# A change to a kernel

A Trainium2 kernel in raw Bass. Each change is traced through the code before it is run; then its result is given, and at the end why.

## The inputs

From the reference program:

~~~python
kernel_name = 'mk_lm_tower_d2_tok_ids768_r4_9e1ddc'
~~~

The reference program's inputs, by name, type and shape:

~~~text
x: int32 [8, 256]
L0_tok_quantum_params: float32 [8000, 3, 6, 2]
L0_tok_post_w: float32 [192, 6]
L0_tok_post_b: float32 [192]
L0_attn_wqkv_r: float32 [48, 144]
L0_attn_wqkv_i: float32 [48, 144]
L0_attn_wqkv_j: float32 [48, 144]
L0_attn_wqkv_k: float32 [48, 144]
L0_attn_wp_r: float32 [48, 48]
L0_attn_wp_i: float32 [48, 48]
L0_attn_wp_j: float32 [48, 48]
L0_attn_wp_k: float32 [48, 48]
L0_attn_bp: float32 [192]
L0_ffn_fc1_w: float32 [768, 192]
L0_ffn_fc1_b: float32 [768]
L0_ffn_fc2_w: float32 [192, 768]
L0_ffn_fc2_b: float32 [192]
L0_ffn_gate_pair: float32 [6, 2, 192]
L0_ffn_atom_in_w: float32 [5, 768, 192]
L0_ffn_atom_in_b: float32 [5, 768]
L0_ffn_atom_out_w: float32 [5, 192, 768]
L0_ffn_atom_out_b: float32 [5, 192]
L0_ffn_balance_bias: float32 [6, 2]
L1_ffn_router_w: float32 [192, 8]
L1_ffn_w_gate: float32 [8, 192, 192]
L1_ffn_w_up: float32 [8, 192, 192]
L1_ffn_w_down: float32 [8, 192, 192]
L1_ffn_ws_gate: float32 [192, 768]
L1_ffn_ws_up: float32 [192, 768]
L1_ffn_ws_down: float32 [768, 192]
L1_ffn_sg_w: float32 [192, 1]
L1_ffn_sg_b: float32 [1]
~~~

## The kernel

This version passes the check below. Parts that the changes do not touch are left out, as marked.

~~~python
import math
from contextlib import ExitStack
import numpy as np
import concourse.bass as bass
from concourse import mybir
from concourse.alu_op_type import AluOpType as ALU
F32 = mybir.dt.float32
F32R = mybir.dt.float32r
I32 = mybir.dt.int32
ACT = mybir.ActivationFunctionType
AX = mybir.AxisListType
P = 128
B, SEQ, D = 8, 256, 192
TPB = SEQ // P
NT = B * TPB
DA, DB = P, D - P
NQ, NL = 6, 3
# ... lines 18 to 27 left out
def angle(layer, rz, q0=0, n=NQ):
    at = (2 * layer + rz) * NQ + q0
# ... lines 30 to 32 left out
        self.eng, self.sem, self.n = eng, sem, 0
# ... lines 34 to 43 left out
def statistics_on_vector(eng, link, sem, buf, stage):
# ... lines 45 to 53 left out
    link(eng.reciprocal(rstd[:, :], rstd[:, :]))
    link(eng.scalar_tensor_tensor(nmr[:, :], mv[:, :, 0], -1.0, rstd[:, :], ALU.mult, ALU.mult))
# ... lines 56 to 61 stand in the diff
    theta, red, sn, cs = buf["theta"], buf["red"], buf["sn"], buf["cs"]
    R, ZM, XP, W, U, M = buf["R"], buf["ZM"], buf["XP"], buf["W"], buf["U"], buf["M"]
    E, PP, TZ, G, OZ, OX, evp = buf["E"], buf["PP"], buf["TZ"], buf["G"], buf["OZ"], buf["OX"], buf["evp"]
# ... lines 65 to 140 left out
    def dot(o, pairs, g=0):
# ... lines 142 to 238 left out
    v.tensor_tensor(evp[:, :, 0:NQ].rearrange("p t q -> p q t"), OZ[:, :, :], OX[:, :, :],
                    ALU.subtract).then_inc(sem["ev_ready"], 1)
NH, HD, NC = 8, 24, 4
QD = HD // NC
NU = NC + 1
HG = 4
# ... lines 245 to 299 stand in the diff
                eng.transpose(misc[:, P * t:P * t + P], buf["xn"][:, b % 2, t, 0:DA], ident[:, :])
# ... lines 301 to 317 stand in the diff
            for hh in range(2):
                for t in range(TPB):
                    at = P * (2 * hh + t)
                    ins = eng.transpose(misc[:, at:at + P], OTs[:, (2 * k + hh) % 4, P * t:P * t + P], ident[:, :])
        elif kind == "max":
            eng.wait_ge(sem["mx_done"], 4 * NH * (b + 1))
            for t in range(TPB):
                ins = eng.transpose(misc[0:NC * NH, P * t:P * t + P], buf["mx"][:, b % 2, t, :], ident[:, :])
        elif kind == "ot":
            eng.wait_ge(sem["o_ready"], 4 * (b + 1))
            for t in range(TPB):
                eng.transpose(misc[:, P * t:P * t + P], buf["o"][:, t, 0:DA], ident[:, :])
            for t in range(TPB):
# ... lines 331 to 445 stand in the diff
        if n >= 4:
# ... lines 447 to 471 stand in the diff
            eng.wait_ge(sem["misc_full"], use[("x", b - 2)] + 1)
        for t in range(TPB):
            k = TPB * b + t
            ins = eng.tensor_scalar(buf["xn"][:, b % 2, t, :], H[:, k, :], buf["rstd"][:, k:k + 1], buf["nmr"][:, k:k + 1],
                                    ALU.mult, ALU.add)
            if t < TPB - 1:
                link(ins)
# ... lines 479 to 578 stand in the diff
SPLIT = (True, False, True)
HI_BASE = (0, 2 * NG, 3 * NG)
def transposed_on_vector(eng, link, sem, buf, ps, k):
    H, xn = buf["H"], buf[f"xn{k}"]
    for t in range(NT):
        eng.tensor_scalar(xn[:, t, :], H[:, t, :], buf["rstd"][:, t:t + 1], buf["nmr"][:, t:t + 1],
                          ALU.mult, ALU.add).then_inc(sem["xt_xn"], 1)
    if SPLIT[k]:
        xa, xb = buf[f"xa{k}"], buf[f"xb{k}"]
        for g in range(NG):
            cols, bank = slice(GW * g, GW * g + GW), 2 * (g % 2)
            eng.wait_ge(sem["xt_hi"], HI_BASE[k] + 2 * (g + 1))
            eng.tensor_tensor(xa[:, 1, cols], ps[:, bank, :], xa[:, 0, cols].bitcast(F32), ALU.subtract).then_inc(sem["xt_lo"], 1)
            eng.tensor_tensor(xb[DB:P, cols], ps[0:DB, bank + 1, :], xb[0:DB, cols].bitcast(F32), ALU.subtract).then_inc(sem["xt_free"], 1)
# ... lines 593 to 603 left out
def transposed_on_scalar(eng, sem, buf, ps, k):
    for g in range(NG):
        cols, bank = slice(GW * g, GW * g + GW), 2 * (g % 2)
        eng.wait_ge(sem["xt_full"], NG * k + g + 1)
        if SPLIT[k]:
            eng.activation(buf[f"xa{k}"][:, 0, cols], ps[:, bank, :], ACT.Copy).then_inc(sem["xt_hi"], 1)
            eng.activation(buf[f"xb{k}"][0:DB, cols], ps[0:DB, bank + 1, :], ACT.Copy).then_inc(sem["xt_hi"], 1)
        else:
            eng.activation(buf["xtA"][:, cols], ps[:, bank, :], ACT.Copy).then_inc(sem["xt_hi"], 1)
            eng.activation(buf["xtB"][:, cols], ps[0:DB, bank + 1, :], ACT.Copy).then_inc(sem["xt_free"], 1)
def x_ready(eng, sem, k, g):
    eng.wait_ge(sem["xt_free"], NG * k + g + 1)
# ... lines 616 to 627 stand in the diff
        eng.dma_start(dst[DB * half:DB * half + DB, 1, :], src[DA:D, :]).then_inc(sem, 16)
HF = 768
MF = HF // P
NCLS, NA = 6, 5
NCT = B * NCLS
LEFT = 3
# ... lines 634 to 640 stand in the diff
    eng.dma_start(buf["gp"][0:NCT, :, :], io["gate_pair"]).then_inc(sem["gate_in"], 16)
    eng.dma_start(buf["bal"][0:NCT, :], io["balance"]).then_inc(sem["gate_in"], 16)
    eng.dma_start(buf["aob"][0:NCT, :, :], io["atom_out_b"]).then_inc(sem["aob_in"], 16)
    eng.dma_start(buf["ain"][:, :, 0, :], io["atom_in"][:, 0:DA, :].rearrange("a p h -> p a h")).then_inc(sem["ain_in"], 16)
    eng.dma_start(buf["ain"][0:DB + 1, :, 1, :], io["atom_in"][:, DA:D + 1, :].rearrange("a p h -> p a h")).then_inc(sem["ain_in"], 16)
    eng.dma_start(buf["aout"][:, :, :, :], io["atom_out"].rearrange("a (m p) d -> p a m d", p=P)).then_inc(sem["aout_in"], 16)
    eng.dma_start(buf["b2"][:, :], io["fc2_b"].partition_broadcast(P)).then_inc(sem["b2_in"], 16)
    for b in range(B):
        eng.dma_start(buf["hc"][NCLS * b:NCLS * b + NCLS, :], buf["H"][0:NCLS, TPB * b, :]).then_inc(sem["hc_in"], 16)
    for b in range(B):
        eng.wait_ge(sem["xt_xn"], TPB * b + 1)
        eng.dma_start(buf["xc"][NCLS * b:NCLS * b + NCLS, :], buf["xn0"][0:NCLS, TPB * b, :]).then_inc(sem["xc_in"], 16)
    eng.wait_ge(sem["cls_done"], 1)
    eng.wait_ge(sem["f0_add"], NT)
    for b in range(B):
        eng.dma_start(buf["H"][0:NCLS, TPB * b, :], buf["hc"][NCLS * b:NCLS * b + NCLS, :]).then_inc(sem["h2_in"], 16)
def ffn0_on_gpsimd(eng, link, sem, buf):
    W, wf = buf["w1"], buf["w1f"]
    eng.wait_ge(sem["w1_in"], 48)
    link(eng.tensor_copy(W[:, 0:4:2, :], wf[:, :, :]))
    eng.tensor_tensor(W[:, 1:4:2, :], wf[:, :, :], W[:, 0:4:2, :].bitcast(F32), ALU.subtract).then_inc(sem["w1_ready"], 1)
# ... lines 662 to 664 left out
    eng.wait_ge(sem["hc_in"], 16 * B)
    for t in range(0, NT, 2):
        eng.wait_ge(sem["xt_xn"], t + 2)
        tiles = buf["H"][:, t:t + 2, :]
        eng.tensor_tensor(tiles, tiles, buf["b2"][:, :].unsqueeze(1).broadcast_to([P, 2, D]), ALU.add).then_inc(sem["b2_added"], 1)
# ... lines 670 to 725 left out
def ffn0_on_scalar(eng, sem, buf, ps):
# ... lines 727 to 730 left out
    eng.activation(buf["ge"][0:NCT, :], buf["gl"][0:NCT, :], ACT.Exp).then_inc(sem["gate_exp"], 1)
# ... lines 732 to 742 left out
    eng.activation(buf["xct"][:, 0, :], ps[:, 0, 0:NCT], ACT.Copy).then_inc(sem["xct_ready"], 1)
    eng.activation(buf["xct"][0:DB, 1, :], ps[0:DB, 0, 64:64 + NCT], ACT.Copy).then_inc(sem["xct_ready"], 1)
    gelus(1)
    eng.wait_ge(sem["mh_zero"], 1)
    for a in range(NA):
        eng.wait_ge(sem["atom_full"], a + 1)
        first, n = (2 * a, 2) if a < LEFT else (a - LEFT, 3)
        for k in range(n):
            cls = first + (k if a < LEFT else 2 * k)
            dst = LEFT + cls % 2 if a < LEFT else cls // 2
            src = ps[:, 1 + a % 2, 0:24 * MF].rearrange("p (m j) -> p m j", j=24)[:, :, k:k + (B - 1) * n + 1:n]
            out = buf["mh"][:, dst, :, :].rearrange("p m (b c) -> p m b c", c=NCLS)[:, :, :, cls]
            eng.activation(out, src, ACT.Gelu).then_inc(sem["atom_act"], 1)
# ... lines 756 to 762 stand in the diff
    C = slice(0, NCT)
    eng.wait_ge(sem["xc_in"], 16 * B)
    eng.wait_ge(sem["gate_in"], 32)
    link(eng.tensor_tensor(gq[C, 0:2, :], gp[C, :, :], xc[C, :].unsqueeze(1).broadcast_to([NCT, 2, D]), ALU.mult))
    link(eng.tensor_tensor(gq[C, 2:4, :], gp[C, :, :], gp[C, :, :], ALU.mult))
    link(eng.tensor_tensor(gq[C, 4, :], xc[C, :], xc[C, :], ALU.mult))
    eng.reduce_sum(gs[C, 0:5], gq[C, :, :], AX.X).then_inc(sem["gate_sq"], 1)
# ... lines 770 to 775 left out
    eng.tensor_scalar(gl[C, :], gl[C, :], gr[C, 0:1], None, ALU.subtract).then_inc(sem["gate_shift"], 1)
# ... lines 777 to 794 left out
    eng.wait_ge(sem["hc_in"], 16 * B)
# ... lines 796 to 798 left out
    eng.scalar_tensor_tensor(buf["hc"][C, :], cand[C, 1, :], gr[C, 1:2], buf["hc"][C, :], ALU.mult, ALU.add).then_inc(sem["cls_done"], 1)
# ... lines 800 to 802 left out
def attn1_on_tensor(eng, sem, buf, ps):
    A, Bm, xn, ident = buf["xtA"], buf["xtB"], buf["xn1"], buf["ident"]
    transposed_on_tensor(eng, sem, buf, ps, 1)
    def scores(b):
# ... lines 807 to 809 left out
        for t, (at, w) in enumerate(((0, P), (P, 2 * P))):
            rows, cols = slice(SEQ * b + P * t, SEQ * b + P * t + P), slice(SEQ * b, SEQ * b + w)
# ... lines 812 to 838 left out
        for t, (at, w) in enumerate(((0, P), (P, 2 * P))):
# ... lines 840 to 875 left out
MR, MA = NE * HE // P, HALL // P
RW = NE + 2
LOROW = 32
NGATE = NE + 1
WC = HF // 2
# ... lines 881 to 890 left out
def ffn1_on_gpsimd(eng, link, sem, buf, io):
# ... lines 892 to 897 left out
        eng.affine_select(out=tile, in_=tile, compare_op=ALU.is_ge, fill=-1e9, base=0, pattern=[[-1, P]],
                          channel_multiplier=1).then_inc(sem["mask_ready"], 1)
# ... lines 900 to 903 left out
    for n in range(NWC):
        eng.wait_ge(sem[f"wgu_in{n % 2}"], 48 * (n // 2 + 1))
        cols, wf, W = slice(WC * n, WC * n + WC), buf["wgf"][:, n % 2, :, :], buf["wgu"]
# ... lines 907 to 919 left out
def ffn1_on_tensor(eng, sem, buf, ps):
    W, wd, hid, ident = buf["wgu"], buf["wd"], buf["hid1"], buf["ident"]
# ... lines 922 to 925 left out
        ins = five(eng, ps[:, 4, RW * t:RW * t + RW], [buf["wr"][:, s, :] for s in range(4)], buf["xa2"], buf["xb2"],
                   slice(P * t, P * t + P), False)
    ins.then_inc(sem["router_psum"], 1)
    def gate_up(g, m):
        n = MA * g + m
        cols = slice(GW * g, GW * g + GW)
# ... lines 932 to 975 left out
def ffn1_on_scalar(eng, sem, buf, ps):
# ... lines 977 to 979 left out
    for k in range(NG):
        rows = slice(0, NGATE)
        cols = slice(GW * k, GW * k + GW)
# ... lines 983 to 985 left out
    for g in range(NG):
        for m in range(MA):
# ... lines 988 to 992 left out
            if m <= MR:
# ... lines 994 to 998 left out
                dst = buf["gb"][:, m % 2, :] if m < MR else buf["gbs"][:, :]
                eng.activation(dst, ps[:, 4 + k % 2, :], ACT.Copy).then_inc(sem["f1_gb"], 1)
def ffn1_on_vector(eng, link, sem, buf, ps):
    statistics_on_vector(eng, link, sem, buf, 3)
    transposed_on_vector(eng, link, sem, buf, ps, 2)
    rl, mx, ga, cmp, rk = (buf[n] for n in ("rl", "rmx", "ga", "cmp", "rk"))
    eng.wait_ge(sem["router_psum"], 1)
    eng.wait_ge(sem["sgb_in"], 16)
    R = ps[:, 4, 0:NT * RW].rearrange("p (t r) -> p t r", r=RW)
    link(eng.reduce_max(mx[:, :], R[:, :, 0:NE], AX.X))
    link(eng.tensor_tensor(rl[:, :, 0:NE], R[:, :, 0:NE], mx[:, :].unsqueeze(2).broadcast_to([P, NT, NE]), ALU.subtract))
    eng.tensor_scalar(rl[:, :, NE], R[:, :, NE], buf["sgb"][:, 0:1], -1.0, ALU.add, ALU.mult).then_inc(sem["router_shift"], 1)
# ... lines 1011 to 1026 left out
    eng.tensor_tensor(ga[:, :, 0:NE], rk[:, :, :], mx[:, :].unsqueeze(2).broadcast_to([P, NT, NE]), ALU.mult).then_inc(sem["gates_ready"], 1)
    def product(n):
# ... lines 1029 to 1032 left out
        eng.tensor_tensor(buf["prod"][:, n % 2, :], ps[:, 2 + n % 2, :], buf["sg"][:, n % 2, :], ALU.mult).then_inc(sem["f1_prod"], 1)
    for k in range(NG):
        eng.wait_ge(sem["gt_hi"], k + 1)
        rows, cols = slice(0, NGATE), slice(GW * k, GW * k + GW)
        eng.tensor_tensor(buf["gt"][LOROW:LOROW + NGATE, cols], ps[rows, 6 + k % 2, :], buf["gt"][rows, cols].bitcast(F32),
                          ALU.subtract).then_inc(sem["gt_done"], 1)
# ... lines 1039 to 1044 left out
            h = buf["H"][:, n, :]
            eng.tensor_tensor(h, ps[:, 6 + n % 2, 0:D], h, ALU.add).then_inc(sem["f1_add"], 1)
# ... lines 1047 to 1053 stand in the diff
        "mh_zero", "xct_ones", "xct_psum", "xct_ready", "atom_full", "atom_act", "cand_full", "cls_done", "h2_in",
        "gate_sq", "gate_root", "gate_shift", "gate_exp", "f0_full", "f0_act", "f0_out", "f0_add",
# ... lines 1056 to 1074 left out
def embedding_on_scalar(eng, sem, buf, ps):
# ... lines 1076 to 1078 left out
    for c in range(4):
        eng.wait_ge(sem["evt_psum"], 4)
        eng.activation(buf["evt"][:, c, :], ps[:, 0, P * c:P * c + P], ACT.Copy).then_inc(sem["evt_ready"], 1)
    for i in range(8):
        eng.wait_ge(sem["emb_psum"], i + 1)
        eng.activation(buf["H"][:, 2 * i:2 * i + 2, :].rearrange("p t d -> p (t d)"), ps[:, 1 + i % 4, 0:2 * D],
                       ACT.Copy).then_inc(sem["h_ready"], 1)
def program(nc, io, out):
    ctx = ExitStack()
    with ctx:
# ... lines 1089 to 1095 stand in the diff
                                ):
            alloc(ctx, buf, name, shape, dt)
        first = ctx.enter_context(ExitStack())
        for name, shape, dt in (("wqkv", [P, 4, NQKV], F32R), ("wp", [P, 2, D], F32), ("wps", [P, 2, D], F32),
                                ("bp", [P, D], F32), ("vsign", [P, NC, NC], F32)):
            alloc(first, buf, name, shape, dt)
        with ExitStack() as scope:
            for name, shape in (("theta", [P, NT, NANG]), ("red", [P, 2, NANG, NT]), ("sn", [P, NANG, NT]),
# ... lines 1104 to 1106 left out
                                ("TZ", [P, 4, NT]), ("G", [P, 48, NT]), ("OZ", [P, NQ, NT]), ("OX", [P, NQ, NT]),
                                ("evp", [P, NT, EVW]), ("evt", [P, 4, P]), ("pw", [P, 4, D]),
                                ("wf", [P, 2, NQKV]), ("wsg", [P, 2, NQKV])):
# ... lines 1110 to 1117 stand in the diff
                                    ("xn", [P, 2, TPB, D], F32), ("xa", [P, 2, SEQ], F32R), ("xb", [P, SEQ], F32R)):
                alloc(scope, buf, name, shape, dt)
# ... lines 1120 to 1130 left out
        for name, shape, dt in (("wgu", [P, 4, 2 * HALL], F32R), ("wd", [P, MA, D], F32), ("sel", [P, MR + 1, P], F32R),
                                ("wgf", [P, 2, 2, WC], F32), ("wrf", [P, 2, RW], F32), ("wr", [P, 4, RW], F32R),
                                ("sgb", [P, 1], F32), ("mask", [P, SCW], F32), ("gt", [P, NT * P], F32R)):
# ... lines 1134 to 1147 left out
        ps = ctx.enter_context(nc.psum_tensor("ps", [P, 8, NBANK], F32))
        block = ctx.enter_context(nc.Block())
        @block.sync
        def _(eng):
# ... lines 1152 to 1156 left out
            for dst, name in ((buf["wp"], "wp"), (buf["wps"], "wp_sign")):
                eng.dma_start(dst[:, 0, :], io[name][0:DA, :]).then_inc(sem["wp_in"], 16)
                eng.dma_start(dst[0:DB, 1, :], io[name][DA:D, :]).then_inc(sem["wp_in"], 16)
# ... lines 1160 to 1171 left out
        def _(eng):
# ... lines 1173 to 1182 left out
            W, wf = buf["wqkv"], buf["wf"]
# ... lines 1184 to 1186 left out
            eng.tensor_tensor(W[:, 1:4:2, :], wf[:, :, :], W[:, 0:4:2, :].bitcast(F32), ALU.subtract).then_inc(sem["wqkv_ready"], 1)
            eng.wait_ge(sem["wp_in"], 64)
            link(eng.tensor_tensor(buf["wp"][:, 0, :], buf["wp"][:, 0, :], buf["wps"][:, 0, :], ALU.mult))
            eng.tensor_tensor(buf["wp"][0:DB, 1, :], buf["wp"][0:DB, 1, :], buf["wps"][0:DB, 1, :], ALU.mult).then_inc(sem["wp_ready"], 1)
            eng.wait_ge(sem["wqkv_ready"], 1)
            eng.wait_ge(sem["h_ready"], 8)
            for s in range(2):
# ... lines 1194 to 1201 stand in the diff
                eng.wait_ge(sem["xn_ready"], b + 1)
                tiles = buf["H"][:, TPB * b:TPB * b + TPB, :]
                eng.tensor_tensor(tiles, tiles, buf["bp"][:, :].unsqueeze(1).broadcast_to([P, TPB, D]), ALU.add).then_inc(sem["bp_added"], 1)
            ffn0_on_gpsimd(eng, link, sem, buf)
            ffn1_on_gpsimd(eng, link, sem, buf, io)
        @block.scalar
        def _(eng):
# ... lines 1209 to 1215 stand in the diff
            attn1_on_scalar(eng, sem, buf, ps)
            root_on_scalar(eng, sem, buf, 3)
            ffn1_on_scalar(eng, sem, buf, ps)
        @block.vector
        def _(eng):
            link = Chain(eng, sem["dve_step"])
            circuit_on_vector(eng, link, sem, buf)
# ... lines 1223 to 1229 stand in the diff
            ffn1_on_vector(eng, link, sem, buf, ps)
        @block.tensor
# ... lines 1232 to 1238 stand in the diff
def quaternion_layout(parts):
    return np.concatenate([np.concatenate([parts[r ^ c] for c in range(NC)], 1) for r in range(NC)], 0)
def arrange(inputs):
    a = {}
    get = lambda n: np.asarray(inputs[n])
# ... lines 1244 to 1247 left out
    sign = np.repeat(np.repeat(np.array(LSIGN, np.float32), D // NC, 0), 3 * D // NC, 1)
    w = np.zeros((D, NQKV), np.float32)
    s = np.zeros((D, NQKV), np.float32)
    for u in range(NU):
# ... lines 1252 to 1258 stand in the diff
    s[:, 2 * NU * P:] = sign[:, 2 * D:]
    a["wqkv"], a["wqkv_sign"] = w, s
    a["wp"] = quaternion_layout([get(f"L0_attn_wp_{c}") for c in "rijk"])
# ... lines 1262 to 1296 left out
~~~

## The check

Each version is built for the chip and then run in the instruction-level simulator with its race detector on. The run must end, and the outputs must be finite and agree with the reference within bounds. A version can fail by a data race, a semaphore race, a deadlock, NaN or inf, wrong values, a read of memory that it has not written, or a refusal by the build. The simulator fills memory that was never written with NaN and refuses most reads of bytes that still belong to an earlier tile. The race detector takes semaphore waits and drains, with what follows from them, as order. Queue order serves between TensorE's matmuls and transposes, except in the row-tile case below; on another engine it does not order a compute instruction's write after an earlier compute instruction's read, whatever the distance. It also counts as data races, when nothing orders them, two engines on one PSUM bank and 32-partition quadrant, reads included; two matmuls from different row tiles of one tiling mode into one bank and quadrant; and two Pool instructions in which different Q7 cores both read or both write the same 16 partitions, the cores being counted from each operand's start partition. A wait on an engine's compute instruction covers its earlier compute instructions. Most reads of SBUF or PSUM bytes last written under another tensor's name are refused, padding included.

## Change 1, to the kernel above

~~~diff
--- before.py
+++ after.py
@@ -56,6 +56,12 @@
 def root_on_scalar(eng, sem, buf, stage):
     eng.wait_ge(sem["var_ready"], stage + 1)
     eng.activation(buf["rstd"][:, :], buf["rstd"][:, :], ACT.Sqrt).then_inc(sem["std_ready"], 1)
+def five(eng, out, w, xa, xb, cols, stationary_is_weight):
+    pairs = [(w[0], xa[:, 0, cols]), (w[1], xa[:, 0, cols]), (w[0], xa[:, 1, cols]), (w[2], xb[:, cols]), (w[3], xb[:, cols])]
+    for n, (ww, xx) in enumerate(pairs):
+        a, b = (ww, xx) if stationary_is_weight else (xx, ww)
+        ins = eng.matmul(out, a, b, start=n == 0, stop=n == 4)
+    return ins
 def circuit_on_vector(eng, link, sem, buf):
     v = eng
     T16 = NT
@@ -245,55 +251,53 @@
 SROW = 3 * 32 + HD
 BIAS_ROWS = 2
 VBLK = 32
-VPAD = P - VBLK
 QSIGN = [[1, -1, -1, -1], [1, 1, -1, 1], [1, 1, 1, -1], [1, -1, 1, 1]]
 VSIGN = [[1, 1, 1, 1], [1, -1, 1, -1], [1, -1, -1, 1], [1, 1, -1, -1]]
 LSIGN = [[1, 1, 1, 1], [-1, 1, -1, 1], [-1, 1, 1, -1], [-1, -1, 1, 1]]
 NQKV = 2 * NU * P + D
-BANK_MAX, BANK_EXP, BANK_AV, BANK_MISC = 0, 2, 6, 7
+BANK_MAX, BANK_EXP, BANK_AV, BANK_MISC = 0, 2, 5, 6
+NEXP = 3
+VSLOT = 4
+LEAD_X, LEAD_U, LEAD_V = -12, -11, -6
+LAG_MAX, LAG_EXP, LAG_AV = 8, 10, 11
+LAG_PAIR, LAG_OT, LAG_PROJ = 13, 20, 22
+STEPS = range(LEAD_X, NH * (B - 1) + LAG_PROJ + 1)
+def head_at(s, lag):
+    n = s - lag
+    return (n // NH, n % NH) if 0 <= n < NH * B else None
+def misc_items(s):
+    items = []
+    if (s - LAG_MAX) % NH == 0 and 0 <= (s - LAG_MAX) // NH < B:
+        items.append(("max", (s - LAG_MAX) // NH))
+    if (s - LEAD_X) % NH == 0 and 0 <= (s - LEAD_X) // NH < B:
+        items.append(("x", (s - LEAD_X) // NH))
+    for u in range(NU):
+        if (s - LEAD_U - u) % NH == 0 and 0 <= (s - LEAD_U - u) // NH < B:
+            items.append(("u", (s - LEAD_U - u) // NH, u))
+    if (s - LEAD_V) % NH == 0 and 0 <= (s - LEAD_V) // NH < B:
+        items.append(("v", (s - LEAD_V) // NH))
+    for k in range(NH // 2):
+        if (s - LAG_PAIR - 2 * k) % NH == 0 and 0 <= (s - LAG_PAIR - 2 * k) // NH < B:
+            items.append(("pair", (s - LAG_PAIR - 2 * k) // NH, k))
+    if (s - LAG_OT) % NH == 0 and 0 <= (s - LAG_OT) // NH < B:
+        items.append(("ot", (s - LAG_OT) // NH))
+    if (s - LAG_PROJ) % NH == 0 and 0 <= (s - LAG_PROJ) // NH < B:
+        items.append(("proj", (s - LAG_PROJ) // NH))
+    assert len(items) <= 2
+    return items
 def misc_uses():
-    at, n = {}, 0
-    for i in range(-2, B):
-        for h in range(NH):
-            for item in misc_items(i, h):
-                at[item] = n
-                n += 1
-        for item in tail_items(i):
-            at[item] = n
-            n += 1
-    return at
-def misc_items(i, h):
-    items = []
-    if i + 2 < B:
-        items += {0: [("x", i + 2)], 2: [("u", i + 2, 0), ("u", i + 2, 1)], 3: [("u", i + 2, 2), ("u", i + 2, 3)],
-                  4: [("u", i + 2, 4), ("v", i + 2)]}.get(h, [])
-    if i >= 0 and h in (3, 5, 7):
-        items.append(("pair", i, (h - 3) // 2))
-    return items
-def tail_items(i):
-    items = []
-    if 0 <= i + 1 < B:
-        items.append(("max", i + 1))
-    if i >= 0:
-        items += [("pair", i, 3), ("ot", i), ("proj", i)]
-    return items
-def attention_on_tensor(nc, eng, sem, buf, ps, base):
+    return {item: n for n, item in enumerate(item for s in STEPS for item in misc_items(s))}
+def wait_misc_done(eng, sem, n):
+    eng.wait_ge(sem[f"misc_free{n % 2}"], n // 2 + 1)
+def attention_on_tensor(nc, eng, sem, buf, ps):
     use = misc_uses()
     W, xa, xb = buf["wqkv"], buf["xa"], buf["xb"]
     QK, VS, PT, OTs, ident = buf["QK"], buf["VS"], buf["PT"], buf["OTs"], buf["ident"]
-    misc = ps[:, BANK_MISC, :]
-    def claim(item):
-        if use[item] > 0:
-            eng.wait_ge(sem["misc_free"], use[item])
-    def five(out, sets, x, stationary_is_weight, ins=None):
-        pairs = [(sets[0], x[0]), (sets[1], x[0]), (sets[0], x[1]), (sets[2], x[2]), (sets[3], x[2])]
-        for n, (w, xx) in enumerate(pairs):
-            a, b = (w, xx) if stationary_is_weight else (xx, w)
-            ins = eng.matmul(out, a, b, start=n == 0, stop=n == 4)
-        return ins
     def do_misc(item):
-        claim(item)
-        kind, b = item[0], item[1]
+        n, kind, b = use[item], item[0], item[1]
+        misc = ps[:, BANK_MISC + n % 2, :]
+        if n >= 2:
+            wait_misc_done(eng, sem, n - 2)
         if kind == "x":
             eng.wait_ge(sem["xn_ready"], b + 1)
             for t in range(TPB):
@@ -301,17 +305,17 @@
             for t in range(TPB):
                 ins = eng.transpose(misc[0:DB, SEQ + P * t:SEQ + P * t + P], buf["xn"][:, b % 2, t, DA:D], ident[:, :])
         elif kind == "u":
-            eng.wait_ge(sem["xs_half"], b + 1)
             u = item[2]
-            x = [xa[:, 0, :], xa[:, 1, :], xb[:, :]]
+            if u == 0:
+                eng.wait_ge(sem["xs_half"], b + 1)
+                wait_misc_done(eng, sem, use[("x", b)])
             for g in range(2):
                 c = (2 * u + g) * P
-                ins = five(misc[:, SEQ * g:SEQ * g + SEQ], [W[:, s, c:c + P] for s in range(4)], x, True)
+                ins = five(eng, misc[:, SEQ * g:SEQ * g + SEQ], [W[:, s, c:c + P] for s in range(4)], xa, xb, slice(0, SEQ), True)
         elif kind == "v":
             for t in range(TPB):
-                cols = slice(P * t, P * t + P)
-                x = [xa[:, 0, cols], xa[:, 1, cols], xb[:, cols]]
-                ins = five(misc[:, D * t:D * t + D], [W[:, s, 2 * NU * P:NQKV] for s in range(4)], x, False)
+                ins = five(eng, misc[:, D * t:D * t + D], [W[:, s, 2 * NU * P:NQKV] for s in range(4)], xa, xb,
+                           slice(P * t, P * t + P), False)
         elif kind == "pair":
             k = item[2]
             eng.wait_ge(sem["av_out"], NH * b + 2 * k + 2)
@@ -331,115 +335,108 @@
                 ins = eng.transpose(misc[0:DB, SEQ + P * t:SEQ + P * t + P], buf["o"][:, t, DA:D], ident[:, :])
         elif kind == "proj":
             eng.wait_ge(sem["ot_half"], b + 1)
+            wait_misc_done(eng, sem, use[("ot", b)])
             for t in range(TPB):
                 out = misc[:, D * t:D * t + D]
                 eng.matmul(out, buf["ot"][:, P * t:P * t + P], buf["wp"][:, 0, :], start=True, stop=False)
                 ins = eng.matmul(out, buf["ot"][0:DB, SEQ + P * t:SEQ + P * t + P], buf["wp"][0:DB, 1, :],
                                  start=False, stop=True)
         ins.then_inc(sem["misc_full"], 1)
-    def scores_for_max(b, h):
-        eng.wait_ge(sem["qk_in"][h], 96 * (b + 1))
-        for k in range(4):
-            t, cp = k // 2, k % 2
-            n = 4 * (NH * b + h) + k
-            if n >= 2:
-                eng.wait_ge(sem["mx_done"], n - 1)
-            for c in (2 * cp, 2 * cp + 1):
-                ins = eng.matmul(ps[:, BANK_MAX + n % 2, SEQ * (c % 2):SEQ * (c % 2) + SEQ],
-                                 QK[0:SROW, b % 2, c, h, P * t:P * t + P], QK[0:SROW, b % 2, NC, h, :],
-                                 start=True, stop=True)
-            ins.then_inc(sem["p1_full"], 1)
-    def scores_for_exp(b, h):
-        if h == 0:
-            eng.wait_ge(sem["nm_in"], 32 * (b + 1))
-        for t in range(TPB):
-            n = 2 * (NH * b + h) + t
-            if n >= 2:
-                eng.wait_ge(sem["exp_done"], n - 1)
-            for cp in range(2):
-                ins = eng.matmul(ps[:, BANK_EXP + 2 * t + cp, :], QK[0:SROW + BIAS_ROWS, b % 2, NC, h, P * t:P * t + P],
-                                 QK[0:SROW + BIAS_ROWS, b % 2, 2 * cp:2 * cp + 2, h, :], start=True, stop=True)
-            ins.then_inc(sem["p2_full"], 1)
+    def scores_for_max(b, h, k):
+        t, cp = k // 2, k % 2
+        n = 4 * (NH * b + h) + k
+        if n >= 2:
+            eng.wait_ge(sem["mx_done"], n - 1)
+        for c in (2 * cp, 2 * cp + 1):
+            ins = eng.matmul(ps[:, BANK_MAX + n % 2, SEQ * (c % 2):SEQ * (c % 2) + SEQ],
+                             QK[0:SROW, b % 2, c, h, P * t:P * t + P], QK[0:SROW, b % 2, NC, h, :],
+                             start=True, stop=True)
+        ins.then_inc(sem["p1_full"], 1)
+    def scores_for_exp(b, h, k):
+        t, cp = k // 2, k % 2
+        n = 4 * (NH * b + h) + k
+        if n >= NEXP:
+            eng.wait_ge(sem["exp_done"], n - NEXP + 1)
+        eng.matmul(ps[:, BANK_EXP + n % NEXP, :], QK[0:SROW + BIAS_ROWS, b % 2, NC, h, P * t:P * t + P],
+                   QK[0:SROW + BIAS_ROWS, b % 2, 2 * cp:2 * cp + 2, h, :], start=True, stop=True).then_inc(sem["p2_full"], 1)
     def values(b, h):
         n = NH * b + h
         if h == 0:
             eng.wait_ge(sem["vs_half"], b + 1)
-        eng.wait_ge(sem["exp_done"], 2 * (n + 1))
+            wait_misc_done(eng, sem, use[("v", b)])
+        eng.wait_ge(sem["exp_done"], 4 * (n + 1))
         if n:
             eng.wait_ge(sem["av_out"], n)
         for t in range(TPB):
             for c in range(NC):
-                at = VPAD + P * h - VBLK * c
-                ins = eng.matmul(ps[:, BANK_AV, 0:SEQ], VS[:, b % 3, t, at:at + P], PT[:, n % 2, t, c, :],
-                                 start=t + c == 0, stop=t == TPB - 1 and c == NC - 1)
+                ins = eng.matmul(ps[VBLK * c:VBLK * c + VBLK, BANK_AV, 0:SEQ], VS[:, b % VSLOT, t, h, :, :].rearrange("p a e -> p (a e)"),
+                                 PT[:, n % 2, t, c, :], start=t == 0, stop=t == TPB - 1)
         ins.then_inc(sem["av_full"], 1)
     eng.wait_ge(sem["wqkv_ready"], 1)
     eng.wait_ge(sem["wp_ready"], 1)
     eng.wait_ge(sem["vs_clear"], 1)
-    for i in range(-2, B):
-        for h in range(NH):
-            if 0 <= i + 1 < B:
-                scores_for_max(i + 1, h)
-            for item in misc_items(i, h):
-                if item[0] != "pair":
-                    do_misc(item)
-            if i >= 0:
-                scores_for_exp(i, h)
-                if h:
-                    values(i, h - 1)
-            for item in misc_items(i, h):
-                if item[0] == "pair":
-                    do_misc(item)
-        for item in tail_items(i):
-            if item == ("pair", i, 3):
-                values(i, NH - 1)
+    for s in STEPS:
+        m, x, v = head_at(s, 0), head_at(s, LAG_EXP), head_at(s, LAG_AV)
+        items = misc_items(s)
+        if m:
+            if m[1] % 2 == 0:
+                eng.wait_ge(sem[f"qk_in{m[1] // 2}"], 96 * (m[0] + 1))
+            scores_for_max(*m, 0)
+            scores_for_max(*m, 1)
+        if x:
+            if x[1] == 0:
+                eng.wait_ge(sem["nm_in"], 32 * (x[0] + 1))
+            scores_for_exp(*x, 0)
+            scores_for_exp(*x, 1)
+        for item in items[:1]:
             do_misc(item)
-def attention_on_scalar(nc, eng, sem, buf, ps, base):
+        for k in (2, 3):
+            if m:
+                scores_for_max(*m, k)
+            if x:
+                scores_for_exp(*x, k)
+            if k == 2 and v:
+                values(*v)
+        for item in items[1:]:
+            do_misc(item)
+def attention_on_scalar(nc, eng, sem, buf, ps):
     use = misc_uses()
-    misc = ps[:, BANK_MISC, :]
-    QK, VS, PT, OTs, HL = buf["QK"], buf["VS"], buf["PT"], buf["OTs"], buf["HL"]
-    def arrive(item):
-        eng.wait_ge(sem["misc_full"], use[item] + 1)
+    VS, PT, OTs, HL = buf["VS"], buf["PT"], buf["OTs"], buf["HL"]
     def do_misc(item):
-        kind, b = item[0], item[1]
+        n, kind, b = use[item], item[0], item[1]
+        misc = ps[:, BANK_MISC + n % 2, :]
+        if kind in ("x", "u", "v", "ot"):
+            eng.wait_ge(sem["misc_full"], n + 1)
         if kind == "x":
-            arrive(item)
             if b:
                 eng.wait_ge(sem["misc_full"], use[("v", b - 1)] + 1)
             eng.activation(buf["xa"][:, 0, :], misc[:, 0:SEQ], ACT.Copy).then_inc(sem["hi_ready"], 1)
             eng.activation(buf["xb"][0:DB, :], misc[0:DB, SEQ:2 * SEQ], ACT.Copy).then_inc(sem["hi_ready"], 1)
         elif kind == "u":
-            arrive(item)
             u = item[2]
-            if b and u == 0:
-                for h in range(NH):
-                    eng.wait_ge(sem["qk_in"][h], 96 * b)
-            eng.activation(HL[:, :, 0, u, :], misc[:, :].rearrange("p (g n) -> p g n", g=2), ACT.Copy).then_inc(sem["hi_ready"], 1)
+            if b >= 2 and u == 0:
+                for j in range(HG):
+                    eng.wait_ge(sem[f"qk_in{j}"], 96 * (b - 1))
+            eng.activation(HL[:, b % 2, 0, u, :, :].rearrange("p g n -> p (g n)"), misc, ACT.Copy).then_inc(sem["hi_ready"], 1)
         elif kind == "v":
-            arrive(item)
-            if b >= 3:
-                eng.wait_ge(sem["av_full"], NH * (b - 2))
+            if b >= VSLOT:
+                eng.wait_ge(sem["av_full"], NH * (b - VSLOT + 1))
             for t in range(TPB):
-                dst = VS[:, b % 3, t, VPAD:VPAD + NH * P].rearrange("p (h a e) -> p h a e", h=NH, e=8)[:, :, 0:NC, 0:QD]
                 src = misc[:, D * t:D * t + D].rearrange("p (h a e) -> p h a e", h=NH, e=QD)
-                ins = eng.activation(dst, src, ACT.Copy)
-                if t == 0:
-                    ins.then_inc(sem["vs_half"], 1)
-                else:
-                    ins.then_inc(sem["misc_free"], 1)
+                eng.activation(VS[:, b % VSLOT, t, :, :, 0:QD], src, ACT.Copy)\
+                   .then_inc(sem["vs_half"] if t == 0 else sem[f"misc_free{n % 2}"], 1)
         elif kind == "ot":
-            arrive(item)
             eng.activation(buf["ot"][:, 0:SEQ], misc[:, 0:SEQ], ACT.Copy).then_inc(sem["ot_half"], 1)
-            eng.activation(buf["ot"][0:DB, SEQ:2 * SEQ], misc[0:DB, SEQ:2 * SEQ], ACT.Copy).then_inc(sem["misc_free"], 1)
-    def exponentials(b, h):
-        for t in range(TPB):
-            n = NH * b + h
-            eng.wait_ge(sem["p2_full"], 2 * n + t + 1)
-            if n >= 2:
-                eng.wait_ge(sem["av_full"], n - 1)
-            eng.activation(PT[:, n % 2, t, :, :].rearrange("p c n -> p (c n)"),
-                           ps[:, BANK_EXP + 2 * t:BANK_EXP + 2 * t + 2, :].rearrange("p k n -> p (k n)"),
-                           ACT.Exp, scale=float(HD) ** -0.5).then_inc(sem["exp_done"], 1)
+            eng.activation(buf["ot"][0:DB, SEQ:2 * SEQ], misc[0:DB, SEQ:2 * SEQ], ACT.Copy).then_inc(sem[f"misc_free{n % 2}"], 1)
+    def exponentials(b, h, k):
+        t, cp = k // 2, k % 2
+        m = NH * b + h
+        n = 4 * m + k
+        eng.wait_ge(sem["p2_full"], n + 1)
+        if m >= 2 and k == 0:
+            eng.wait_ge(sem["av_full"], m - 1)
+        eng.activation(PT[:, m % 2, t, 2 * cp:2 * cp + 2, :].rearrange("p c n -> p (c n)"), ps[:, BANK_EXP + n % NEXP, :],
+                       ACT.Exp, scale=float(HD) ** -0.5).then_inc(sem["exp_done"], 1)
     def copy_out(b, h):
         n = NH * b + h
         eng.wait_ge(sem["av_full"], n + 1)
@@ -447,25 +444,28 @@
             m = n - 4
             eng.wait_ge(sem["misc_full"], use[("pair", m // NH, m % NH // 2)] + 1)
         eng.activation(OTs[:, h % 4, :], ps[:, BANK_AV, 0:SEQ], ACT.Copy).then_inc(sem["av_out"], 1)
-    for i in range(-2, B):
-        for h in range(NH):
-            for item in misc_items(i, h):
-                do_misc(item)
-            if i >= 0:
-                exponentials(i, h)
-                if h:
-                    copy_out(i, h - 1)
-        for item in tail_items(i):
-            if item == ("pair", i, 3):
-                copy_out(i, NH - 1)
+    for s in STEPS:
+        x, v = head_at(s, LAG_EXP), head_at(s, LAG_AV)
+        items = misc_items(s)
+        if x:
+            exponentials(*x, 0)
+        for item in items[:1]:
             do_misc(item)
-def attention_on_vector(nc, eng, link, sem, buf, ps, base):
+        if x:
+            exponentials(*x, 1)
+            exponentials(*x, 2)
+        if v:
+            copy_out(*v)
+        for item in items[1:]:
+            do_misc(item)
+        if x:
+            exponentials(*x, 3)
+def attention_on_vector(nc, eng, link, sem, buf, ps):
     use = misc_uses()
-    misc = ps[:, BANK_MISC, :]
     H, HL = buf["H"], buf["HL"]
     hi_seen = [0]
-    def hi():
-        hi_seen[0] += 1
+    def hi(n=1):
+        hi_seen[0] += n
         eng.wait_ge(sem["hi_ready"], hi_seen[0])
     def normalize(b):
         if b >= 2:
@@ -479,100 +479,103 @@
             else:
                 ins.then_inc(sem["xn_ready"], 1)
     def do_misc(item):
-        kind, b = item[0], item[1]
+        n, kind, b = use[item], item[0], item[1]
+        misc, free = ps[:, BANK_MISC + n % 2, :], sem[f"misc_free{n % 2}"]
         if kind == "x":
-            hi()
-            hi()
+            hi(2)
             eng.tensor_tensor(buf["xa"][:, 1, :], misc[:, 0:SEQ], buf["xa"][:, 0, :].bitcast(F32), ALU.subtract).then_inc(sem["xs_half"], 1)
             eng.tensor_tensor(buf["xb"][DB:P, :], misc[0:DB, SEQ:2 * SEQ], buf["xb"][0:DB, :].bitcast(F32),
-                              ALU.subtract).then_inc(sem["misc_free"], 1)
+                              ALU.subtract).then_inc(free, 1)
         elif kind == "u":
             u = item[2]
             hi()
-            eng.tensor_tensor(HL[:, :, 1, u, :], misc[:, :].rearrange("p (g n) -> p g n", g=2),
-                              HL[:, :, 0, u, :].bitcast(F32), ALU.subtract).then_inc(sem["misc_free"], 1)
+            halves = [HL[:, b % 2, k, u, :, :].rearrange("p g n -> p (g n)") for k in range(2)]
+            eng.tensor_tensor(halves[1], misc, halves[0].bitcast(F32), ALU.subtract).then_inc(free, 1)
         elif kind == "pair":
             k = item[2]
-            eng.wait_ge(sem["misc_full"], use[item] + 1)
-            G = misc[:, :].rearrange("p (g e) -> p g e", e=8)
+            eng.wait_ge(sem["misc_full"], n + 1)
+            G = misc.rearrange("p (g e) -> p g e", e=8)
             link(eng.reciprocal(buf["rec"][:, :], G[:, 0:64:NC, QD]))
             link(eng.tensor_tensor(buf["rs"][:, :, :, :], buf["rec"][:, :].rearrange("p (k c) -> p k c", c=NC).unsqueeze(3).broadcast_to([P, 4, NC, NC]),
                                    buf["vsign"][:, :, :].unsqueeze(1).broadcast_to([P, 4, NC, NC]), ALU.mult))
             TM = buf["TM"]
             eng.tensor_tensor(TM[:, :, :, :, :].rearrange("p c k a e -> p k c a e"),
                               G[:, :, 0:QD].rearrange("p (k c a) e -> p k c a e", c=NC, a=NC),
-                              buf["rs"][:, :, :, :].unsqueeze(4).broadcast_to([P, 4, NC, NC, QD]), ALU.mult).then_inc(sem["misc_free"], 1)
-            eng.wait_ge(sem["misc_free"], use[item] + 1)
+                              buf["rs"][:, :, :, :].unsqueeze(4).broadcast_to([P, 4, NC, NC, QD]), ALU.mult).then_inc(free, 1)
+            wait_misc_done(eng, sem, n)
             T0, T1, T2, T3 = (TM[:, c, :, :, :] for c in range(NC))
             f = lambda a: a.rearrange("p k (x y) e -> p (k x) y e", y=2)
             link(eng.tensor_tensor(f(T0), f(T0), f(T1)[:, :, ::-1, :], ALU.add))
             g = lambda a: a.rearrange("p k (x y) e -> p k x (y e)", y=2)
             link(eng.tensor_tensor(g(T0), g(T0), g(T2)[:, :, ::-1, :], ALU.add))
+            if b and k == 0:
+                eng.wait_ge(sem["misc_full"], use[("ot", b - 1)] + 1)
             dst = buf["o"][:, :, 2 * HD * k:2 * HD * k + 2 * HD].rearrange("p t (h a e) -> p h t a e", h=2, a=NC)
             m = lambda a: a.rearrange("p (h t) a e -> p h t a e", h=2)
             eng.tensor_tensor(dst, m(T0), m(T3[:, :, ::-1, :]), ALU.add).then_inc(sem["o_ready"], 1)
             eng.wait_ge(sem["o_ready"], 4 * b + k + 1)
         elif kind == "max":
-            eng.wait_ge(sem["misc_full"], use[item] + 1)
+            eng.wait_ge(sem["misc_full"], n + 1)
             if b:
                 eng.wait_ge(sem["nm_in"], 32 * b)
             M = NC * NH
             eng.tensor_scalar(buf["nm"][0:M, 0, :], misc[0:M, 0:SEQ], -1.0, None, ALU.mult).then_inc(sem["nm_ready"], 1)
             eng.wait_ge(sem["nm_ready"], b + 1)
             eng.scalar_tensor_tensor(buf["nm"][0:M, 1, :], misc[0:M, 0:SEQ], -1.0, buf["nm"][0:M, 0, :].bitcast(F32),
-                                     ALU.mult, ALU.subtract).then_inc(sem["misc_free"], 1)
+                                     ALU.mult, ALU.subtract).then_inc(free, 1)
         elif kind == "proj":
-            eng.wait_ge(sem["misc_full"], use[item] + 1)
+            eng.wait_ge(sem["misc_full"], n + 1)
             eng.wait_ge(sem["bp_added"], b + 1)
             dst = H[:, TPB * b:TPB * b + TPB, :]
-            eng.tensor_tensor(dst, misc[:, 0:TPB * D].rearrange("p (t d) -> p t d", t=TPB), dst, ALU.add).then_inc(sem["misc_free"], 1)
-    def maxima(b, h):
-        if b >= 2 and h == 0:
+            eng.tensor_tensor(dst, misc[:, 0:TPB * D].rearrange("p (t d) -> p t d", t=TPB), dst, ALU.add).then_inc(free, 1)
+    def maximum(b, h, k):
+        t, cp = k // 2, k % 2
+        n = 4 * (NH * b + h) + k
+        if b >= 2 and h == 0 and k == 0:
             eng.wait_ge(sem["misc_full"], use[("max", b - 2)] + 1)
-        for k in range(4):
-            t, cp = k // 2, k % 2
-            n = 4 * (NH * b + h) + k
-            eng.wait_ge(sem["p1_full"], n + 1)
-            eng.reduce_max(buf["mx"][:, b % 2, t, :].rearrange("p (c h) -> p c h", h=NH)[:, 2 * cp:2 * cp + 2, h],
-                           ps[:, BANK_MAX + n % 2, :].rearrange("p (c n) -> p c n", c=2), AX.X).then_inc(sem["mx_done"], 1)
+        eng.wait_ge(sem["p1_full"], n + 1)
+        eng.reduce_max(buf["mx"][:, b % 2, t, :].rearrange("p (c h) -> p c h", h=NH)[:, 2 * cp:2 * cp + 2, h],
+                       ps[:, BANK_MAX + n % 2, :].rearrange("p (c n) -> p c n", c=2), AX.X).then_inc(sem["mx_done"], 1)
     normalize(0)
-    for i in range(-2, B):
-        for h in range(NH):
-            if 0 <= i + 1 < B:
-                maxima(i + 1, h)
-            for item in misc_items(i, h):
-                do_misc(item)
-        if i + 3 < B:
-            normalize(i + 3)
-        for item in tail_items(i):
+    for s in STEPS:
+        m = head_at(s, 0)
+        items = misc_items(s)
+        if m:
+            for k in range(3):
+                maximum(*m, k)
+        for item in items[:1]:
             do_misc(item)
+        if m:
+            maximum(*m, 3)
+        for item in items[1:]:
+            do_misc(item)
+        if (s - LEAD_X) % NH == NH - 2 and (s - LEAD_X) // NH + 1 < B:
+            normalize((s - LEAD_X) // NH + 1)
 def attention_on_sync(nc, eng, sem, buf):
     use = misc_uses()
     QK, HL, nm = buf["QK"], buf["HL"], buf["nm"]
-    def maxima_rows(b):
-        eng.wait_ge(sem["nm_ready"], b + 1)
-        eng.wait_ge(sem["misc_free"], use[("max", b)] + 1)
-        if b >= 2:
-            eng.wait_ge(sem["p2_full"], 2 * NH * (b - 1))
-        for k in range(2):
-            eng.dma_start(QK[SROW + k:SROW + k + 1, b % 2, 0:NC, :, :].bitcast(F32),
-                          nm[0:NC * NH, k, :].bitcast(F32)).then_inc(sem["nm_in"], 16)
     eng.wait_ge(sem["qk_clear"], 2)
-    for i in range(-2, B):
-        b = i + 2
-        if b < B:
-            eng.wait_ge(sem["misc_free"], use[("u", b, NU - 1)] + 1)
-            for h in range(NH):
-                if b >= 2:
-                    eng.wait_ge(sem["p2_full"], 2 * (NH * (b - 2) + h + 1))
-                g, j = h // HG, h % HG
-                src = HL[32 * j:32 * j + HD, g, :, :, :]
-                for blk, parts in ((0, [(0, 0, NU)]), (1, [(1, 0, NC), (0, NC, NU)]), (2, [(0, 0, NC), (1, NC, NU)]), (3, [(1, 0, NU)])):
-                    for half, u0, u1 in parts:
-                        eng.dma_start(QK[32 * blk:32 * blk + HD, b % 2, u0:u1, h, :].bitcast(F32),
-                                      src[:, half, u0:u1, :].bitcast(F32)).then_inc(sem["qk_in"][h], 16)
-        if 0 <= i + 1 < B:
-            maxima_rows(i + 1)
+    for s in STEPS:
+        if ("max", (s - LAG_MAX) // NH) in misc_items(s):
+            b = (s - LAG_MAX) // NH
+            eng.wait_ge(sem["nm_ready"], b + 1)
+            wait_misc_done(eng, sem, use[("max", b)])
+            if b >= 2:
+                eng.wait_ge(sem["p2_full"], 4 * NH * (b - 1))
+            for k in range(2):
+                eng.dma_start(QK[SROW + k:SROW + k + 1, b % 2, 0:NC, :, :].bitcast(F32),
+                              nm[0:NC * NH, k, :].bitcast(F32)).then_inc(sem["nm_in"], 16)
+        n = s - LAG_EXP + 2 * NH - 1
+        b, j = n // NH, n % NH // 2
+        if n % 2 == 0 and 0 <= b < B:
+            wait_misc_done(eng, sem, use[("u", b, NU - 1)])
+            wait_misc_done(eng, sem, use[("u", b, NU - 2)])
+            if b >= 2:
+                eng.wait_ge(sem["p2_full"], 4 * (NH * (b - 2) + 2 * j + 2))
+            for blk, parts in ((0, [(0, 0, NU)]), (1, [(1, 0, NC), (0, NC, NU)]), (2, [(0, 0, NC), (1, NC, NU)]), (3, [(1, 0, NU)])):
+                for half, u0, u1 in parts:
+                    eng.dma_start(QK[32 * blk:32 * blk + HD, b % 2, u0:u1, 2 * j:2 * j + 2, :].rearrange("r u g n -> r u (g n)").bitcast(F32),
+                                  HL[32 * j:32 * j + HD, b % 2, half, u0:u1, :, :].rearrange("r u g n -> r u (g n)").bitcast(F32)).then_inc(sem[f"qk_in{j}"], 16)
 GT = 4
 NG = NT // GT
 GW = GT * P
@@ -616,12 +619,6 @@
     eng.wait_ge(sem["xt_hi"], HI_BASE[k] + (2 if SPLIT[k] else 1) * (g + 1))
     if SPLIT[k]:
         eng.wait_ge(sem["xt_lo"], NG * (k // 2) + g + 1)
-def five(eng, out, w, xa, xb, cols, stationary_is_weight):
-    pairs = [(w[0], xa[:, 0, cols]), (w[1], xa[:, 0, cols]), (w[0], xa[:, 1, cols]), (w[2], xb[:, cols]), (w[3], xb[:, cols])]
-    for n, (ww, xx) in enumerate(pairs):
-        a, b = (ww, xx) if stationary_is_weight else (xx, ww)
-        ins = eng.matmul(out, a, b, start=n == 0, stop=n == 4)
-    return ins
 def load_runs(eng, dst, src, sem):
     eng.dma_start(dst[:, 0, :], src[0:DA, :]).then_inc(sem, 16)
     for half in range(2):
@@ -634,7 +631,7 @@
 def classes_of(atom):
     return slice(2 * atom, 2 * atom + 2) if atom < LEFT else slice(atom - LEFT, NCLS, 2)
 def ffn0_on_sync(eng, sem, buf, io):
-    eng.wait_ge(sem["misc_free"], len(misc_uses()))
+    wait_misc_done(eng, sem, len(misc_uses()) - 1)
     load_runs(eng, buf["w1f"], io["fc1"], sem["w1_in"])
     eng.dma_start(buf["b1"][:, :], io["fc1_b"]).then_inc(sem["b1_in"], 16)
     eng.dma_start(buf["w2"][:, :, :], io["fc2"].rearrange("(m p) d -> p m d", p=P)).then_inc(sem["w2_in"], 16)
@@ -756,7 +753,7 @@
     gelus(2)
     gelus(3)
 def ffn0_on_vector(eng, link, sem, buf, ps):
-    eng.wait_ge(sem["misc_free"], len(misc_uses()))
+    wait_misc_done(eng, sem, len(misc_uses()) - 1)
     statistics_on_vector(eng, link, sem, buf, 1)
     transposed_on_vector(eng, link, sem, buf, ps, 0)
     xc, gp, gq, gs, gl, ge, gr = (buf[n] for n in ("xc", "gp", "gq", "gs", "gl", "ge", "gr"))
@@ -1047,7 +1044,7 @@
 SEMS = ["ids_in", "theta_in", "angles_ready", "trig_ready", "ev_ready", "ident_zero", "ident_ready", "pw_zero", "pw_in",
         "evt_psum", "evt_ready", "emb_psum", "h_ready", "dve_step", "pool_step", "out_sent",
         "var_ready", "std_ready", "wqkv_in", "wqkv_ready", "wp_in", "wp_ready", "bp_in", "bp_added", "vsign_in",
-        "vs_clear", "qk_clear", "xn_ready", "misc_full", "misc_free", "hi_ready", "xs_half", "vs_half", "ot_half",
+        "vs_clear", "qk_clear", "xn_ready", "misc_full", "misc_free0", "misc_free1", "qk_in0", "qk_in1", "qk_in2", "qk_in3", "hi_ready", "xs_half", "vs_half", "ot_half",
         "p1_full", "mx_done", "nm_ready", "nm_in", "p2_full", "exp_done", "av_full", "av_out", "o_ready",
         "xt_xn", "xt_full", "xt_hi", "xt_lo", "xt_free",
         "w1_in", "w1_ready", "b1_in", "w2_in", "b2_in", "b2_added", "gate_in", "aob_in", "ain_in", "aout_in", "hc_in", "xc_in",
@@ -1089,7 +1086,6 @@
         def alloc(scope, buf, name, shape, dt=F32):
             buf[name] = scope.enter_context(nc.sbuf_tensor(name, shape, dt))
         sem = {n: ctx.enter_context(nc.semaphore(n)) for n in SEMS}
-        sem["qk_in"] = [ctx.enter_context(nc.semaphore(f"qk_in{h}")) for h in range(NH)]
         buf = {}
         for name, shape, dt in (("H", [P, NT, D], F32), ("ident", [P, P], F32), ("st", [P, NT, 6], F32),
                                 ("mv", [P, NT, 2], F32), ("rstd", [P, NT], F32), ("nmr", [P, NT], F32),
@@ -1110,8 +1106,8 @@
                 alloc(scope, buf, name, shape)
             alloc(scope, buf, "ids", [P, NT], I32)
         with ExitStack() as scope:
-            for name, shape, dt in (("QK", [P, 2, NU, NH, SEQ], F32R), ("HL", [P, 2, 2, NU, SEQ], F32R),
-                                    ("VS", [P, 3, TPB, VPAD + NH * P], F32), ("PT", [P, 2, TPB, NC, SEQ], F32),
+            for name, shape, dt in (("QK", [P, 2, NU, NH, SEQ], F32R), ("HL", [P, 2, 2, NU, 2, SEQ], F32R),
+                                    ("VS", [P, VSLOT, TPB, NH, NC, VBLK // NC], F32), ("PT", [P, 2, TPB, NC, SEQ], F32),
                                     ("OTs", [P, 4, SEQ], F32), ("o", [P, TPB, D], F32), ("ot", [P, 2 * SEQ], F32),
                                     ("TM", [P, NC, 4, NC, QD], F32), ("rec", [P, 16], F32), ("rs", [P, 4, NC, NC], F32),
                                     ("nm", [P, 2, SEQ], F32R), ("mx", [P, 2, TPB, NC * NH], F32),
@@ -1194,8 +1190,9 @@
                 link(eng.memset(buf["QK"][:, s, :, :, :].rearrange("p u h n -> p (u h n)").bitcast(F32), 0.0))
                 eng.memset(buf["QK"][96:P, s, NC, :, :].rearrange("p h n -> p (h n)").bitcast(F32), 1.0).then_inc(sem["qk_clear"], 1)
                 eng.wait_ge(sem["qk_clear"], s + 1)
-            link(eng.memset(buf["VS"][:, :, :, :], 0.0))
-            eng.memset(buf["VS"][:, :, :, VPAD:VPAD + NH * P].rearrange("p s t (h w) -> p (s t) h w", h=NH)[:, :, :, QD:QD + 1], 1.0)\
+            VS = buf["VS"][:, :, :, :, :, :].rearrange("p s t h a e -> p (s t h a) e")
+            link(eng.memset(VS, 0.0))
+            eng.memset(VS[:, ::NC, QD:QD + 1], 1.0)\
                .then_inc(sem["vs_clear"], 1)
             eng.wait_ge(sem["bp_in"], 16)
             for b in range(B):
@@ -1209,7 +1206,7 @@
             embedding_on_scalar(eng, sem, buf, ps)
             root_on_scalar(eng, sem, buf, 0)
             eng.wait_ge(sem["vs_clear"], 1)
-            attention_on_scalar(nc, eng, sem, buf, ps, 0)
+            attention_on_scalar(nc, eng, sem, buf, ps)
             root_on_scalar(eng, sem, buf, 1)
             ffn0_on_scalar(eng, sem, buf, ps)
             root_on_scalar(eng, sem, buf, 2)
@@ -1223,7 +1220,7 @@
             eng.wait_ge(sem["h_ready"], 8)
             statistics_on_vector(eng, link, sem, buf, 0)
             eng.wait_ge(sem["vsign_in"], 16)
-            attention_on_vector(nc, eng, link, sem, buf, ps, 0)
+            attention_on_vector(nc, eng, link, sem, buf, ps)
             ffn0_on_vector(eng, link, sem, buf, ps)
             attn1_on_vector(eng, link, sem, buf, ps)
             eng.wait_ge(sem["a1_add"], NT)
@@ -1232,7 +1229,7 @@
         def _(eng):
             embedding_on_tensor(eng, sem, buf, ps)
             eng.wait_ge(sem["h_ready"], 8)
-            attention_on_tensor(nc, eng, sem, buf, ps, 0)
+            attention_on_tensor(nc, eng, sem, buf, ps)
             ffn0_on_tensor(eng, sem, buf, ps)
             attn1_on_tensor(eng, sem, buf, ps)
             ffn1_on_tensor(eng, sem, buf, ps)
@@ -1252,7 +1249,7 @@
         for h in range(NH):
             for comp in range(NC):
                 src = (0 if u < NC else D) + h * HD + ((u ^ comp) if u < NC else comp) * QD
-                dst = (2 * u + h // HG) * P + 32 * (h % HG) + comp * QD
+                dst = (2 * u + h % 2) * P + 32 * (h // 2) + comp * QD
                 w[:, dst:dst + QD] = full[:, src:src + QD]
                 s[:, dst:dst + QD] = sign[:, src:src + QD] * (QSIGN[u][comp] if u < NC else 1)
     w[:, 2 * NU * P:] = full[:, 2 * D:]
~~~

### Trace

1. The diff, hunk by hunk.
- `five` moves up and takes xa, xb and cols.
- Constants: `BANK_AV` 5, `BANK_MISC` 6 and 7 by parity, `NEXP=3` exp banks 2-4, `VSLOT=4`, and a flat `STEPS` schedule.
- Tensor part: misc items alternate banks. Max and exp scores are split by k. `values` writes 32-partition column tiles.
- Scalar part: HL slot is `b % 2`, VS slot is `b % 4`, exponentials run per bank.
- Vector part: `misc_free0/1`, `maximum` per k, a new `o` wait, `normalize` moved.
- Sync part: head pairs on `qk_in0..3` replace eight per-head semaphores.
- ffn0 waits, SEMS, allocations of HL and VS, the VS memset and the weight column order change.

2. The schedule. STEPS runs -12..78. By s mod 8 the items are 0: max,u3; 1: u4,pair2; 2: v; 3: pair3; 4: x,ot; 5: u0,pair0; 6: u1,proj; 7: u2,pair1. None exceeds two, so the assert holds. There are 14 x 8 = 112 items; the last is proj(7) at s=78, n=111.

3. Do the split misc semaphores count correctly? Tensor waits `misc_free{n%2} >= (n-2)//2+1` before item n, and each item raises its semaphore once (Scalar for v and ot, Vector otherwise). Item n+2 cannot start before item n is freed, so no two increments of one parity overlap. The ffn0 wait asks `misc_free1 >= 56`. Item 110 is ot(7), and proj waits for it through `wait_misc_done(eng, sem, use[("ot", b)])`. The last wait therefore covers all items.

4. PSUM. Exp n waits for exp n-3 and max n waits for maximum n-2. `values` writes bank 5, partitions 32c..32c+31, with K=128, so only column tiles differ. Starts at t=0 clear one quadrant each; the Trainium skill's PSUM page makes the zero region bank x written quadrants, so the t=1 matmuls accumulate properly. All 128 rows are written before `copy_out`, which precedes the next head through `av_out`.

5. Layout. VS for head h is 32 columns, a*8+e, with ones at e=6, a=0 from `VS[:, ::NC, QD:QD+1]`. That reproduces rows 32c+8a+e of the old shifted window. Weights go to `(2*u + h%2)*P + 32*(h//2)`; the DMA reads `HL[32*j.., b%2, half, u, g]` with g=h%2, j=h//2, into heads 2j, 2j+1. The indices agree.

6. Space per partition. The attention scope is 81920 QK + 40960 HL + 8192 VS + 16384 PT + 4096 OTs + 14144 for the rest = 165696. The `first` tensors are 27456 and the permanent ones 13440, giving 206592 bytes against about 208 KiB. It fits, with 1792 more than before.

7. Deadlock? Tensor at step s needs exp results and copy_out from step s-1, and Vector's maxima 2 and 3 from s-1. Vector's maximum 2 needs Tensor's max 2, which sits after item 0, itself gated only by item n-2. `copy_out(n)` at n+11 needs pair(n-4), at n+9 or earlier. Sync's max(b) at 8b+8 precedes its use at 8b+10. DMA (b,3) needs exp of step 8b+1 and is read at 8b+6. No cycle appears.

8. Reused SBUF. `o` is rewritten by pair(b,0) after ot(b-1)'s `misc_full`. xa waits for v(b-1), VS for `av_full >= 8(b-3)`, and HL for `qk_in{j} >= 96*(b-1)` from b=2. QK slots wait on `p2_full >= 4*(NH*(b-2)+2*j+2)`. VS is fully cleared and HL fully written before reading. These close on their own lines.

9. Is each `qk_in{j}` wait met only by its own batch? One (b,j) is six DMAs, 96 counts. Tensor waits `96*(b+1)` at step 8b+2j. For b>=2, Sync's `p2_full` wait needs exp of batch b-2 head 2j+1, at step 8(b-1)+2j+3, which is after Tensor's batch b-1 wait at 8(b-1)+2j. Those batches are separated.

10. Batch 1 has no such wait, since `if b >= 2` skips it. DMA (1,j) waits only for u(1,4) and u(1,3). u(1,4) is at s = -11+4+8 = 1, its Tensor part issued in step 1. Tensor has then waited only on `qk_in0` (step 0); the wait on `qk_in1 >= 96` is at step 2 and on `qk_in2` at step 4. Sync reaches (1,1) at its s=5 and (1,2) at s=7, before the max(0) block at s=8. Beyond these two waits, nothing paces these copies by Tensor steps.

11. Does anything else make (0,1) land first? The old Scalar code did: `if b and u == 0` waited for all `qk_in` at `96*b`, so u(1,0) followed every batch 0 DMA. The new line reads `if b >= 2 and u == 0`, so u(1,*) goes ahead into HL slot 1. Vector's increment for u(1,4) follows maxima of heads 0 and 1 only, both j=0. No printed wait on the path to (1,1) covers (0,1).

12. Consequence. The six (0,1) DMAs and the six (1,1) DMAs may both be in flight on `qk_in1`, while Tensor waits for 96. The Trainium skill's DMA page warns that two DMAs in flight sharing a semaphore can fill each other's count, and that one queue gives no completion order. The wait can be met by a mixture, with part of QK slot 0 for heads 2 and 3 not landed. The same holds for `qk_in2`. For j=0 the step 0 wait orders it; for j=3 the `nm_ready` wait of max(0), which needs all batch 0 maxima, orders it.

13. Weighing. Banks, layout, space and the schedule close. The one open place is `qk_in1` and `qk_in2` between batches 0 and 1. In time, the batch 0 copies may well finish first, but the order is not established by any wait, and a race detector would be expected to report the shared semaphore first. The forecast is a semaphore race, with some chance that it goes unreported.

Verdict before the run: it fails with a semaphore race (chance of passing: 30 in 100).

### Result

The version failed with a semaphore race.

~~~text
SemaphoreRace: SP (I-113) increments semaphore 132:qk_in1 from 96 to 112 and is not ordered after PE (I-5056)'s wait for it >= 96, which can be met by SP (I-81) (incremented it to 16), SP (I-82) (incremented it to 32), SP (I-83) (incremented it to 48), SP (I-84) (incremented it to 64), SP (I-85) (incremented it to 80), SP (I-86) (incremented it to 96) and also by SP (I-82) (incremented it to 32), SP (I-83) (incremented it to 48), SP (I-84) (incremented it to 64), SP (I-85) (incremented it to 80), SP (I-86) (incremented it to 96) and this update: on hardware the wait may pass after either.
~~~

## Trying a fix

Steps 10 to 12 found it: I-113 is batch 1's first `qk_in1` copy, and I-81 to I-86 are batch 0's six. Sync must see `96 * b` before issuing batch b. That also protects Scalar's `96 * (b - 1)` waits and leaves batch 1's projections early.

~~~diff
--- before.py
+++ after.py
@@ -573,4 +573,6 @@
             if b >= 2:
                 eng.wait_ge(sem["p2_full"], 4 * (NH * (b - 2) + 2 * j + 2))
+            if b:
+                eng.wait_ge(sem[f"qk_in{j}"], 96 * b)
             for blk, parts in ((0, [(0, 0, NU)]), (1, [(1, 0, NC), (0, NC, NU)]), (2, [(0, 0, NC), (1, NC, NU)]), (3, [(1, 0, NU)])):
                 for half, u0, u1 in parts:
~~~

Every later increment of `qk_in{j}` now follows all increments that a wait for `96 * b` counts, whether Tensor or Scalar holds that wait. Sync waits only for copies it has already issued, six of 16 per batch, so no cycle arises. No space or semaphore is added. The remaining risk is a second fault hidden behind this one in the rebuilt schedule, although PSUM banks, slots and the other counters recount cleanly. Chance of passing: 86 in 100.

The patched version passed the check.

The patched version passed, though it was not run on a chip. The patch cures the fault: `96 * b` adds order only in batch 1 for j=1 and j=2, and gives up the overlap of those copies with batch 0's copies on the same semaphore. It leaves Scalar's early refill of HL. No run tested `qk_in2` alone. The forecast's "six of 16 per batch" counts one semaphore: six copies per head pair, each adding 16, and 24 copies per batch over the four.

## Why change 1 failed

One rule decides it: an increment that a wait did not count, and with which the wait could also be met in place of one that it counted, is safe only if ordered after the wait or after the increments that it counted. Before the change, Scalar's `if b and u == 0` awaited every `qk_in` at `96 * b` before refilling HL. The skill's DMA page says that two DMAs in flight on one semaphore can fill each other's count, so a chip could read unlanded QK rows.

The trace in hindsight. The forecast of a semaphore race was right. Steps 10 to 12 decided it, and they hold.

Step 8 is false for HL: it lists `qk_in{j} >= 96*(b-1)` and says "These close on their own lines". At b=2 that wait is for 96 on the shared semaphore, so for j=1 and j=2 batch 1 copies can help meet it while a batch 0 copy still reads HL slot 0. In the patched version Sync issues batch 1's copies only after all six of batch 0's on that semaphore have landed, so Scalar's wait is closed too.

The result settles step 13's doubt whether the checker would report it. It names `qk_in1` only; `qk_in2` follows from the same lines, and the patch covers both. Step 7 is false where it calls the first item of a step "gated only by item n-2": `do_misc` also waits, for example, for `av_out` before a pair and for `mx_done` before a max. It also leaves out waits within one step, such as `scores_for_exp` with k=3 on the exponential with k=0 of the same head. Its conclusion that no cycle appears agrees with the patched version's pass.

To carry over. When a buffer becomes double-buffered and a wait for its previous DMA batch is relaxed, check every semaphore shared by successive batches: every increment of the next batch must be ordered after each wait on the earlier batch's full count, or after the increments that the wait counts, unless the batches use separate semaphores.
